# A change to a kernel

A Trainium2 kernel in raw Bass. Each change is traced through the code before it is run; then its result is given, and at the end why.

## The inputs

From the reference program:

~~~python
kernel_name = 'mk_gnn_resnorm_d1_gnn_r32_950bf6'
~~~

The reference program's inputs, by name, type and shape:

~~~text
x: float32 [50000, 128]
src: int32 [50000]
dst: int32 [50000]
edge_attr_3: float32 [50000, 3]
edge_weight: float32 [50000]
L0_gnn_W_up0: float32 [32, 32]
L0_gnn_W_up1: float32 [32, 32]
L0_gnn_mlp_w0: float32 [8, 64]
L0_gnn_mlp_b0: float32 [64]
L0_gnn_mlp_w1: float32 [64, 64]
L0_gnn_mlp_b1: float32 [64]
L0_gnn_mlp_w2: float32 [64, 128]
L0_gnn_mlp_b2: float32 [128]
L0_gnn_W_out0: float32 [64, 32]
L0_gnn_W_out1: float32 [64, 32]
~~~

## The kernel

This version passes the check below. Parts that the changes do not touch are left out, as marked.

~~~python
from contextlib import ExitStack
import concourse.bass as bass
from concourse import mybir
from concourse.alu_op_type import AluOpType as ALU
F32 = mybir.dt.float32
I32 = mybir.dt.int32
ACT = mybir.ActivationFunctionType
AX_X = mybir.AxisListType.X
P = 128
N = 50000
E = 50000
D = 128
MUL = 32
NB = 8
HID = 64
AVG = 16.0
EPS = 1e-5
G = 4
ROWE = G * P
UNITS = -(-E // ROWE)
FULL = E // ROWE
TILES = UNITS * G
PAIRS = UNITS // 2
LAG = 6
RING = 4
SRING = 8
STATS_AFTER = 4
NORM_AFTER = STATS_AFTER + 1
RATE = 3 / 4
FAR = 100.0
DENSE_FROM = 4
SPARE = (G + 1) * P
MIDW = 9 * MUL
ROWS = 13
CHUNK = P * ROWS
CHUNKS = N // CHUNK
REST = N - CHUNKS * CHUNK
PIECE = 625
PIECES = N // PIECE
PIECES_FIRST = 2
ROUNDS = 3
SSTEPS = 5 + 3 * ROUNDS
RSQRT_BITS = float(0x5f3759df)
assert UNITS % 2 == 0 and LAG <= SRING and (UNITS - 2) % SRING == 0 and UNITS <= P and FULL == UNITS - 1 and FULL >= 96
assert NORM_AFTER > STATS_AFTER and NORM_AFTER > RING // 2 and (UNITS - 2) % RING == 0 and CHUNKS % 2 == 0 and PIECES % 2 == 0 and N % PIECE == 0 and REST <= P
def bass_gnn(nc, x, src, dst, edge_vec, edge_len, W_up0, W_up1, w0, b0, w1, b1, w2, b2, W_out0, W_out1, out):
    acc = nc.dram_tensor("acc", (N + SPARE, D), F32, kind="Internal").ap()
    ctx = ExitStack()
    with ctx:
        def sb(name, shape, dt=F32):
            return ctx.enter_context(nc.sbuf_tensor(name, shape, dt))
        def psum(name, shape):
            return ctx.enter_context(nc.psum_tensor(name, shape, F32))
        def sem(name):
            return ctx.enter_context(nc.semaphore(name))
        ident = sb("ident", [P, P])
        backward = sb("backward", [P, P])
        earlier = sb("earlier", [P, P])
        dump_row = sb("dump_row", [P, G], I32)
        dump_rowf = sb("dump_rowf", [P, G])
        zeros = sb("zeros", [P, SPARE // P, D])
        minus_k = sb("minus_k", [P, NB])
        up_raw = sb("up_raw", [P, D])
        up = sb("up", [P, D])
        mlp0_raw = sb("mlp0_raw", [G * NB, 2, 2 * HID])
        mlp0 = sb("mlp0", [G * NB, 2, 2 * HID])
        mlp1 = sb("mlp1", [2 * HID, 2 * HID])
        mlp2 = sb("mlp2", [2 * HID, 2, D])
        start = sb("start", [HID, 2])
        bias0 = sb("bias0", [2 * HID, 1])
# ... lines 71 to 75 left out
        dst_raw = sb("dst_raw", [UNITS, G, P], I32)
        src_rawf = sb("src_rawf", [UNITS, G, P])
        dst_rawf = sb("dst_rawf", [UNITS, G, P])
        len_raw = sb("len_raw", [UNITS, G, P])
        vec_raw = sb("vec_raw", [UNITS, G, P, 3])
        low_raw = sb("low_raw", [UNITS, G])
        high_raw = sb("high_raw", [UNITS, G])
        low = sb("low", [1, UNITS, G])
        high = sb("high", [1, UNITS, G])
        meet = sb("meet", [1, UNITS, G * (G - 1) // 2])
        meet_too = sb("meet_too", [1, UNITS, G * (G - 1) // 2])
        piece_int = sb("piece_int", [1, UNITS], I32)
        pieces = sb("pieces", [1, UNITS])
        meet_unit = sb("meet_unit", [1, UNITS])
        by_index = sb("by_index", [1, PAIRS])
        scatter_orders = sb("scatter_orders", [1, UNITS], I32)
        least = [sb(f"least{k}", [1, 2 * P]) for k in range(2)]
        final_int = sb("final_int", [1, PAIRS], I32)
        rising = sb("rising", [1, PAIRS])
        final = sb("final", [1, 1 + PAIRS])
# ... lines 96 to 101 left out
        index = sb("index", [P, UNITS, 2, G], I32)
        vec_all = sb("vec_all", [P, TILES, 3])
        vec_sq = sb("vec_sq", [P, TILES, 3])
        norm = sb("norm", [P, TILES])
        len_all = sb("len_all", [P, TILES])
        beyond = sb("beyond", [P, TILES])
        len_clip = sb("len_clip", [P, TILES])
        basis_all = sb("basis_all", [P, TILES, NB])
        sender = sb("sender", [P, SRING, G, D])
        basis = sb("basis", [P, 2, G * NB])
# ... lines 112 to 124 left out
        sumT = sb("sumT", [P, 2, G, 2, P])
        msg = sb("msg", [P, RING, G, D])
        total = sb("total", [P, 4, ROWS, D])
        normed = sb("normed", [P, 2, ROWS, D])
# ... lines 129 to 154 left out
        acc_init = [sem(f"acc_init{b}") for b in range(2)]
        spare_rows = sem("spare_rows")
        table_step = sem("table_step")
        scatter_tables = sem("scatter_tables")
        tables = sem("tables")
        dve_pre = sem("dve_pre")
        act_pre = sem("act_pre")
        dump_ready = sem("dump_ready")
        prepared = sem("prepared")
        directions_ready = sem("directions_ready")
        weights = sem("weights")
        zeroed = sem("zeroed")
        index_in = sem("index_in")
        pool_passed = sem("pool_passed")
        sp_passed = sem("sp_passed")
        gathered = [sem(f"gathered{b}") for b in range(2)]
        basis_staged = sem("basis_staged")
        basisT_ps = sem("basisT_ps")
        senderT_ps = sem("senderT_ps")
        dst_ps = sem("dst_ps")
        basisT_ready = sem("basisT_ready")
        senderT_ready = sem("senderT_ready")
        hid0_ps = sem("hid0_ps")
        hid0_ready = sem("hid0_ready")
        hid1_ps = sem("hid1_ps")
# ... lines 180 to 186 left out
        rowf_ready = sem("rowf_ready")
        dve_step = sem("dve_step")
        dve_step_dot = sem("dve_step_dot")
        wts_ready = sem("wts_ready")
        mid_ready = sem("mid_ready")
        sum_ps = [sem(f"sum_ps{r}") for r in range(2)]
        sum_ready = [sem(f"sum_ready{r}") for r in range(2)]
        msg_ps = sem("msg_ps")
        msg_ready = sem("msg_ready")
        scattered = [[sem(f"scattered{b}_{i}") for i in range(G)] for b in range(2)]
        total_in = [sem(f"total_in{b}") for b in range(2)]
        stat_step = sem("stat_step")
        shift_ready = sem("shift_ready")
        stats_ready = sem("stats_ready")
        normed_ready = sem("normed_ready")
        stored = [sem(f"stored{b}") for b in range(2)]
        block = ctx.enter_context(nc.Block())
        WEIGHT_DMAS = 1 + 3 + G + 2 + 2 + 4 + 1 + 4
        def load_edges(engine, arrays):
            for to, v, w in arrays:
                flat = v if w == 1 else v.rearrange("e c -> (e c)")
                rows = to[:, :, :].rearrange("r q p -> r (q p)") if w == 1 else to[:, :, :, :].rearrange("r q p c -> r (q p c)")
                engine.dma_start(rows[0:96, :], flat[0:96 * ROWE * w].rearrange("(r e) -> r e", r=96)
                                 ).then_inc(edges_in, 16)
            engine.wait_ge(cleared, 4)
            for to, v, w in arrays:
                flat = v if w == 1 else v.rearrange("e c -> (e c)")
                rows = to[:, :, :].rearrange("r q p -> r (q p)") if w == 1 else to[:, :, :, :].rearrange("r q p c -> r (q p c)")
                for r0, r1 in ((96, FULL), (FULL, UNITS)):
                    n = (min(E, r1 * ROWE) - r0 * ROWE) * w
                    engine.dma_start(rows[r0:r1, 0:n // (r1 - r0)],
                                     flat[r0 * ROWE * w:r0 * ROWE * w + n].rearrange("(r e) -> r e", r=r1 - r0)
                                     ).then_inc(edges_in, 16)
        def column(v):
            return v.rearrange("(k a) -> k a", a=1)
        def wide(a, axis, n):
            a = a.unsqueeze(axis)
            shape = list(a.shape)
            shape[axis] = n
            return a.broadcast_to(shape)
        def turns(a, w):
            return a.rearrange("p (j w) (q r) -> p w q j r", w=2, r=2)[:, w]
        def row_tiles(a, w):
            return a[:, w:w + 3:2, 0:UNITS].rearrange("p q (j r) -> p q j r", r=2)
        @block.sync
        def _(sp):
            load_edges(sp, [(dst_raw, dst, 1), (vec_raw, edge_vec, 3)])
            sp.wait_ge(zeroed, 1)
            sp.dma_start(acc[N:N + SPARE, :].rearrange("(p k) d -> p k d", p=P), zeros[:, :, :]).then_inc(spare_rows, 16)
            def copy(h, b, waits=True):
                if waits:
                    sp.wait_ge(acc_init[b], 16 * h)
                    sp.sem_inc(sp_passed, 1)
                rows = bass.ds(N - PIECE - (2 * h + b) * PIECE, PIECE)
                to, of = (a[rows, :].rearrange("n d -> (n d)").rearrange("(p f) -> p f", p=P) for a in (acc, x))
                sp.dma_start(to, of).then_inc(acc_init[b], 16)
            for k in range(PIECES_FIRST):
                copy(k // 2, k % 2, waits=k >= 2)
# ... lines 245 to 259 left out
            for h in range(2):
                for k in range(2):
                    w = W_out0 if h == 0 and k == 0 else W_out1
                    sp.dma_start(out_raw[2 * MUL * k:2 * MUL * (k + 1), h, MUL * k:MUL * (k + 1)], w
                                 ).then_inc(loaded, 16)
# ... lines 265 to 270 left out
            def load(h, b):
                c = 2 * h + b
                sp.wait_ge(stats_ready, c + 1)
                sp.wait_ge(normed_ready, c + 1)
                sp.dma_start(total[:, bass.ds(2 * (h % 2) + b, 1), :, :].rearrange("p b r d -> p (b r d)"),
                             acc[bass.ds(N - CHUNK - c * CHUNK, CHUNK), :].rearrange("(p r) d -> p (r d)", p=P)
                             ).then_inc(total_in[b], 16)
            def landed(j):
                for i in range(G):
                    sp.wait_ge(scattered[1][i], 16 * j + 16)
            def store(h, b):
                c = 2 * h + b
                sp.wait_ge(normed_ready, c + 5)
                sp.sem_inc(sp_passed, 1)
                sp.dma_start(out[bass.ds(N - CHUNK - c * CHUNK, CHUNK), :].rearrange("(p r) d -> p (r d)", p=P),
                             normed[:, b, :, :].rearrange("p r d -> p (r d)")).then_inc(stored[b], 16)
            def orders_of(at):
                order = sp.value_load(dense_orders[0:1, bass.ds(at, 1)], min_val=0, max_val=2 * CHUNKS - 2)
                return [(order // 4, b, (order // 2 if b else order) % 2) for b in range(2)]
            def pair(j, stores=True):
                if stores:
                    for h, b, now in orders_of(j + 1):
                        with sp.If(now):
                            store(h, b)
                for h, b, now in orders_of(j + NORM_AFTER):
                    with sp.If(now):
                        landed(j)
                        load(h, b)
            with sp.Fori(0, PAIRS - 1) as j:
                pair(j)
            pair(PAIRS - 1, stores=False)
            landed(PAIRS - 1)
            done = sp.value_load(done_count[0:1, 0:1], min_val=0, max_val=CHUNKS - 1)
            with sp.If(done % 2):
# ... lines 305 to 310 left out
            sp.wait_ge(normed_ready, CHUNKS + 1)
            sp.dma_start(total[0:REST, CHUNKS % 4, 0, :], acc[0:REST, :]).then_inc(total_in[0], 16)
            for b in range(2):
                sp.wait_ge(stored[b], 16 * (CHUNKS // 2 + 2 - b))
        @block.gpsimd
        def _(pool):
# ... lines 317 to 324 left out
            pool.memset(out_raw[:, :, :], 0.0).then_inc(consts, 1)
            for k in range(NB):
                pool.memset(minus_k[:, k:k + 1], float(-k))
            pool.memset(ident[:, :], 0.0)
            pool.memset(backward[:, :], 0.0)
            pool.iota(by_index[:, :], [[1, PAIRS]], base=0, channel_multiplier=0,
                      allow_small_or_imprecise_dtypes=True)
            pool.memset(final[:, :], 0.0)
            pool.memset(dense_orders[:, :], 0)
            for a in least:
                pool.memset(a[:, :], float(N))
            pool.memset(earlier[:, :], 1.0).then_inc(consts, 1)
            pool.wait_ge(consts, 2)
            pool.affine_select(out=ident[:, :], in_=ident[:, :], compare_op=ALU.not_equal, fill=1.0,
                               base=0, pattern=[[-1, P]], channel_multiplier=1).then_inc(consts, 1)
            pool.affine_select(out=backward[:, :], in_=backward[:, :], compare_op=ALU.not_equal, fill=1.0,
                               base=1 - UNITS, pattern=[[1, P]], channel_multiplier=1).then_inc(consts, 1)
            pool.affine_select(out=earlier[:, :], in_=earlier[:, :], compare_op=ALU.is_gt, fill=0.0,
                               base=0, pattern=[[-1, P]], channel_multiplier=1).then_inc(consts, 1)
            def gathers(u):
                if u >= 2:
                    pool.wait_ge(gathered[u % 2], 16 * G * (u // 2))
                if u >= SRING:
                    pool.wait_ge(senderT_ps, u - SRING + 1)
                for i in range(G):
                    pool.indirect_dma_start(sender[:, u % SRING, i, :], None, x,
                                            bass.IndirectOffsetOnAxis(ap=index[:, u, 0, i:i + 1], axis=0)
                                            ).then_inc(gathered[u % 2], 16)
            def scatters(v):
                c = v % 2
                order = pool.value_load(scatter_orders[0:1, v:v + 1], min_val=2, max_val=2 * PIECES - 1)
                pool.wait_ge(acc_init[0], 16 * (order // 4) + 16)
                pool.wait_ge(acc_init[1], 16 * ((order + 2) // 4))
                meets = order % 2
                pool.wait_ge(rows_ready, v + 1)
                pool.wait_ge(msg_ready, v + 1)
                if v >= 1:
                    for i in range(G):
                        pool.wait_ge(scattered[1 - c][i], 16 * ((v + 1) // 2))
                for i in range(G):
                    if i >= 1:
                        if v >= 2:
                            pool.wait_ge(scattered[c][i - 1], 16 * (v // 2) + 16 * meets)
                        else:
                            pool.wait_ge(scattered[c][i - 1], 16)
                    pool.sem_inc(pool_passed, 1)
                    pool.indirect_dma_start(acc, bass.IndirectOffsetOnAxis(ap=index[:, v, 1, i:i + 1], axis=0),
                                            msg[:, v % RING, i, :], None, compute_op=ALU.add
                                            ).then_inc(scattered[c][i], 16)
            pool.wait_ge(index_in, 1)
            for u in range(LAG):
                gathers(u)
            pool.wait_ge(spare_rows, 16)
            pool.wait_ge(scatter_tables, 1)
            for v in range(UNITS):
                if v + LAG < UNITS:
                    gathers(v + LAG)
                scatters(v)
        @block.tensor
        def _(pe):
            pe.wait_ge(consts, 5)
            pe.wait_ge(edges_f32, 1)
            pe.wait_ge(edges_in, 16 * 12)
            for a, to in ((src_rawf, ps_src), (dst_rawf, ps_dst), (len_raw, ps_len)):
                for q in range(G):
                    mm = pe.transpose(to[:, q, 0:UNITS], a[:, q, :], backward[0:UNITS, 0:UNITS])
                mm.then_inc(planes, 1)
            for c, to in enumerate(ps_vec):
                for q in range(G):
                    mm = pe.transpose(to[:, q, 0:UNITS], vec_raw[:, q, :, c], backward[0:UNITS, 0:UNITS])
                mm.then_inc(planes, 1)
            pe.wait_ge(tile_ends, 2)
            for a, to in ((low_raw, ps_low), (high_raw, ps_high)):
                for q in range(G):
                    mm = pe.transpose(to[0:1, q, 0:UNITS], a[:, q:q + 1], backward[0:UNITS, 0:UNITS])
                mm.then_inc(ends_ps, 1)
            pe.wait_ge(weights, 6)
# ... lines 402 to 405 left out
            def turn(u, k):
                b = k % 2
                pe.wait_ge(basis_staged, u + 1)
                if k >= 1:
                    pe.wait_ge(hid1_ready, u)
                pe.transpose(ps_hid[0:G * NB, 2, :], basis[:, b, :], ident[:, :]).then_inc(basisT_ps, 1)
                if k >= 1:
                    pe.wait_ge(same_ready, u)
                for i in range(G):
                    mm = pe.transpose(ps_dst[:, i, :], dst_now[:, b, i:i + 1].broadcast_to([P, P]), ident[:, :])
                mm.then_inc(dst_ps, 1)
                pe.wait_ge(gathered[b], u * (16 * G // 2) + 16 * G - 16 * G * b // 2)
                if k >= 1:
                    pe.wait_ge(senderT_ready, u)
                for i in range(G):
                    mm = pe.transpose(ps_sT[:, P * i:P * (i + 1)], sender[:, k % SRING, i, :], ident[:, :])
                mm.then_inc(senderT_ps, 1)
            def hidden0(u, k):
                b = k % 2
                pe.wait_ge(basisT_ready, u + 1)
                for q in range(2):
                    mm = pe.matmul(ps_hid[:, q, :], mlp0[:, q, :], basisT[:, b, :], start=True, stop=True)
                mm.then_inc(hid0_ps, 1)
            def hidden1(u, k):
                pe.wait_ge(hid0_ready, u + 1)
                pe.matmul(ps_hid[:, 2:4, :], mlp1[:, :], hid0[:, k % 2, :], start=True, stop=True
                          ).then_inc(hid1_ps, 1)
            def project_up(u, k):
                b = k % 2
                pe.wait_ge(senderT_ready, u + 1)
                if k >= 1:
                    pe.wait_ge(up_used, u)
                for i in range(G):
                    mm = pe.matmul(ps_up[:, i, :], senderT[:, b, P * i:P * (i + 1)], up[:, :], start=True, stop=True)
                mm.then_inc(up_ps, 1)
            def radial(u, k):
                b = k % 2
                pe.wait_ge(hid1_ready, u + 1)
                for i in range(G):
                    mm = pe.matmul(ps_wts[:, i, :], hid1[:, b, P * (i // 2):P * (i // 2 + 1)], mlp2[:, i % 2, :],
                                   start=True, stop=True)
                mm.then_inc(wts_ps, 1)
            def sums(v, k, r):
                b = k % 2
                if r == 0:
                    pe.wait_ge(mid_ready, v + 1)
                if k >= 1:
                    pe.wait_ge(sum_ready[r], v)
                for i in range(2):
                    for h in range(2):
                        mm = pe.matmul(ps_sum[r][:, i, h, :], mid[:, b, 2 * r + i, P * h:P * (h + 1)],
                                       same[:, b, 2 * r + i, :], start=True, stop=True)
                mm.then_inc(sum_ps[r], 1)
            def project_out(v, k):
                b = k % 2
                if k >= 1:
                    pe.wait_ge(msg_ready, v)
                for i in range(G):
                    if i % 2 == 0:
                        pe.wait_ge(sum_ready[i // 2], v + 1)
                    for h in range(2):
                        mm = pe.matmul(ps_msg[:, i, 2 * MUL * h:2 * MUL * (h + 1)], sumT[:, b, i, h, :],
                                       outw[:, h, :], start=True, stop=True)
                mm.then_inc(msg_ps, 1)
# ... lines 470 to 490 left out
                    unit(SRING * j + k, SRING + k)
            unit(UNITS - 2, UNITS - 2)
            unit(UNITS - 1, UNITS - 1, following=False)
            unit(UNITS, UNITS, tail=True)
        @block.scalar
        def _(act):
            load_edges(act, [(src_raw, src, 1), (len_raw, edge_len, 1)])
            for b in range(2):
                act.dma_start(start[:, b:b + 1], column(b0)).then_inc(stored[b], 16)
            len_units = len_all[:, :].rearrange("p (v i) -> p v i", i=G)
            vec_units = vec_all[:, :, :].rearrange("p (v i) c -> p v i c", i=G)
            for k, (a, to) in enumerate([(ps_len, len_units)] + [(ps_vec[c], vec_units[:, :, :, c]) for c in range(3)]):
                act.wait_ge(planes, 3 + k)
                for w in range(2):
                    mm = act.copy(turns(to, w), row_tiles(a, w))
                mm.then_inc(act_planes, 1)
            act.wait_ge(dve_pre, 3)
            for k in range(NB):
                mm = act.activation(basis_all[:, :, k], len_clip[:, :], ACT.Square, scale=float(NB - 1),
# ... lines 510 to 519 left out
            for k in range(4):
                for h in range(2):
                    rows = slice(MUL * k, MUL * (k + 1))
                    y = 3 ** 0.5 if k == 2 or (k == 0 and h == 1) else 1.0
                    mm = act.mul(outw[rows, h, :], out_raw[rows, h, :], by * y)
                mm.then_inc(weights, 1)
            def stage(u, k):
                b = k % 2
                act.copy(basis[:, b, :].rearrange("p (i k) -> p i k", k=NB), basis_all[:, bass.ds(u * G, G), :])
                act.copy(dst_now[:, b, :], dst_all[:, bass.ds(u, 1), :].rearrange("p v i -> p (v i)")
                         ).then_inc(basis_staged, 1)
            def sums_out(v, k, r):
                b = k % 2
                act.wait_ge(sum_ps[r], v + 1)
                act.copy(sumT[:, b, 2 * r:2 * r + 2, :, :], ps_sum[r][:, :, :, :]).then_inc(sum_ready[r], 1)
            def msg_out(v, k):
                b = k % 2
                act.wait_ge(msg_ps, v + 1)
                slot = bass.ds(v % RING, 1)
                if k >= RING:
                    for i in range(G):
                        act.wait_ge(scattered[b][i], 8 * (v - b) - 8 * RING + 16)
                act.copy(msg[:, slot, :, 0:MUL].rearrange("p s i k -> p (s i) k"), ps_msg[:, :, 0:MUL])
                act.copy(msg[:, slot, :, MUL:D].rearrange("p s i (k c) -> p (s i) c k", c=3),
                         ps_msg[:, :, MUL:D].rearrange("p i (c k) -> p i c k", c=3)).then_inc(msg_ready, 1)
            def turned(u, k, stage_next=True):
                b = k % 2
                act.wait_ge(basisT_ps, u + 1)
                act.copy(basisT[:, b, :], ps_hid[0:G * NB, 2, :]).then_inc(basisT_ready, 1)
                act.wait_ge(senderT_ps, u + 1)
                act.copy(senderT[:, b, :], ps_sT[:, :]).then_inc(senderT_ready, 1)
                if stage_next:
                    stage(u + 2, k)
            def silu0(u, k):
                act.wait_ge(hid0_ps, u + 1)
                act.activation(hid0[:, k % 2, :], ps_hid[:, 0:2, :].rearrange("p q e -> p (q e)"), ACT.Silu,
                               bias=bias0[:, :]).then_inc(hid0_ready, 1)
# ... lines 557 to 578 left out
            def normalise(h, b, part, rows=ROWS, parts=P, store=False):
                c = 2 * h + b
                if part == 0:
                    act.wait_ge(shift_ready, c + 1)
                    act.wait_ge(stored[b], 16 * h + 16)
                quarter = bass.ds(2 * (h % 2) + b, 1)
                half = (rows + 1) // 2
                for r in (range(half, rows) if part else range(half)):
                    mm = act.activation(normed[0:parts, b, r, :],
                                        total[0:parts, quarter, r, :].rearrange("p b d -> p (b d)"), ACT.Identity,
                                        scale=rstd[0:parts, b, r:r + 1], bias=shift[0:parts, b, r:r + 1])
                if part == 0 and rows > 1:
                    return
                mm.then_inc(normed_ready, 1)
                if not store:
                    return
                act.wait_ge(normed_ready, c + 5)
                if parts == P:
                    to = out[bass.ds(N - CHUNK - c * CHUNK, CHUNK), :].rearrange("(p r) d -> p (r d)", p=P)
                    act.dma_start(to, normed[:, b, :, :].rearrange("p r d -> p (r d)")).then_inc(stored[b], 16)
                else:
                    act.dma_start(out[0:parts, :], normed[0:parts, b, 0, :]).then_inc(stored[b], 16)
            def pair(j, k):
                order = act.value_load(dense_orders[0:1, bass.ds(j, 1)], min_val=0, max_val=2 * CHUNKS - 2)
                for part in range(2):
                    def dense():
                        for b in range(2):
                            with act.If((order // 2 if b else order) % 2):
                                normalise(order // 4, b, part)
                    unit(2 * j + part, k + part, meanwhile=dense)
            stage(0, 0)
            stage(1, 1)
            turned(0, 0)
            first = RING // 2 + 1
            for u in range(2 * first):
                unit(u, u)
# ... lines 615 to 623 left out
                    normalise(done // 2, 1, part, store=True)
            with act.If(CHUNKS - 1 - done):
                with act.Fori((done + 1) // 2, CHUNKS // 2) as h:
                    for b in range(2):
                        for part in range(2):
                            normalise(h, b, part, store=True)
            normalise(CHUNKS // 2, 0, 0, 1, REST, store=True)
        @block.vector
        def _(dve):
            dve.memset(zeros[:, :, :], 0.0).then_inc(zeroed, 1)
            dve.wait_ge(edges_in, 16 * 12)
            dve.tensor_copy(src_rawf[:, :, :], src_raw[:, :, :])
            dve.tensor_copy(dst_rawf[:, :, :], dst_raw[:, :, :]).then_inc(edges_f32, 1)
            dve.wait_ge(edges_f32, 1)
            dve.tensor_reduce(low_raw[:, :], dst_rawf[:, :, :], AX_X, ALU.min).then_inc(tile_ends, 1)
            dve.tensor_reduce(high_raw[:, :], dst_rawf[:, :, :], AX_X, ALU.max).then_inc(tile_ends, 1)
            dve.wait_ge(planes, 1)
            for w in range(2):
                mm = dve.tensor_copy(turns(index[:, 0:UNITS, 0, :], w), row_tiles(ps_src, w))
# ... lines 643 to 647 left out
            for w in range(2):
                dve.tensor_scalar(turns(low[:, :, :], w), row_tiles(ps_high[0:1, :, :], w), -1.0, float(N - 1),
                                  ALU.mult, ALU.add)
                mm = dve.tensor_scalar(turns(high[:, :, :], w), row_tiles(ps_low[0:1, :, :], w), -1.0, float(N - 1),
                                       ALU.mult, ALU.add)
            mm.then_inc(prepared, 1)
            dve.wait_ge(act_planes, 4)
# ... lines 655 to 659 left out
            dve.wait_ge(act_planes, 4)
            dve.tensor_scalar(len_clip[:, :], len_all[:, :], 0.0, 1.0, ALU.max, ALU.min).then_inc(dve_pre, 1)
            dve.tensor_scalar(beyond[:, :], len_all[:, :], 1.0, FAR, ALU.is_gt, ALU.mult).then_inc(dve_pre, 1)
            dve.wait_ge(dve_pre, 2)
            dve.tensor_tensor(len_clip[:, :], len_clip[:, :], beyond[:, :], ALU.add).then_inc(dve_pre, 1)
            dve.tensor_tensor(vec_sq[:, :, :], vec_all[:, :, :], vec_all[:, :, :], ALU.mult).then_inc(dve_pre, 1)
            dve.wait_ge(dve_pre, 4)
            dve.tensor_reduce(norm[:, :], vec_sq[:, :, :], AX_X, ALU.add).then_inc(dve_pre, 1)
            def directions():
                dve.wait_ge(act_pre, 3)
                dve.tensor_scalar(norm[:, :], norm[:, :], 1e-12, None, ALU.add).then_inc(dve_pre, 1)
                dve.wait_ge(dve_pre, 6)
                dve.reciprocal(norm[:, :], norm[:, :]).then_inc(dve_pre, 1)
                dve.wait_ge(dve_pre, 7)
                dve.tensor_tensor(vec_all[:, :, :], vec_all[:, :, :], wide(norm[:, :], 2, 3), ALU.mult
                                  ).then_inc(directions_ready, 1)
                dve.wait_ge(directions_ready, 1)
            steps = [0]
            def link(ins):
                steps[0] += 1
                ins.then_inc(table_step, 1)
                dve.wait_ge(table_step, steps[0])
            def make_scatter_orders():
                at = 0
                for apart in range(1, G):
                    n = G - apart
                    dve.tensor_tensor(meet[:, :, at:at + n], high[:, :, 0:n], low[:, :, apart:G], ALU.is_ge)
                    mm = dve.tensor_tensor(meet_too[:, :, at:at + n], high[:, :, apart:G], low[:, :, 0:n], ALU.is_ge)
                    at += n
                link(mm)
                link(dve.tensor_tensor(meet[:, :, :], meet[:, :, :], meet_too[:, :, :], ALU.mult))
                link(dve.tensor_reduce(meet_unit[:, :], meet[:, :, :], AX_X, ALU.max))
                link(dve.tensor_reduce(pieces[:, :], high[:, :, :], AX_X, ALU.max))
                link(dve.tensor_scalar(piece_int[:, :], pieces[:, :], -(PIECE - 1) / 2, 1.0 / PIECE, ALU.add, ALU.mult))
                link(dve.tensor_copy(pieces[:, :], piece_int[:, :]))
                link(dve.tensor_scalar(pieces[:, :], pieces[:, :], 1.0, float(PIECES - 1), ALU.max, ALU.min))
                dve.scalar_tensor_tensor(out=scatter_orders[:, :], in0=pieces[:, :], scalar=2.0, in1=meet_unit[:, :],
                                         op0=ALU.mult, op1=ALU.add).then_inc(scatter_tables, 1)
            def make_dense_orders():
                link(dve.tensor_reduce(least[0][:, 0:UNITS], low[:, :, :], AX_X, ALU.min))
                link(dve.tensor_copy(least[1][:, 0:UNITS], least[0][:, 1:UNITS + 1]))
                now, reach = 1, 1
                link(dve.tensor_scalar(least[0][:, 0:UNITS], least[1][:, 0:UNITS], float(N), None, ALU.min))
                now = 0
                while reach < UNITS:
                    link(dve.tensor_tensor(least[1 - now][:, 0:UNITS], least[now][:, 0:UNITS],
                                           least[now][:, reach:UNITS + reach], ALU.min))
                    now, reach = 1 - now, 2 * reach
                by_pair = least[now][:, 0:UNITS].rearrange("p (j b) -> p j b", b=2)[:, :, 1]
                link(dve.tensor_scalar(final_int[:, :], by_pair, -(CHUNK - 1) / 2, 1.0 / CHUNK, ALU.add, ALU.mult))
                link(dve.tensor_copy(rising[:, :], final_int[:, :]))
                link(dve.tensor_scalar(rising[:, :], rising[:, :], float(CHUNKS - 1), None, ALU.min))
                link(dve.memset(rising[:, 0:DENSE_FROM], 0.0))
                link(dve.scalar_tensor_tensor(out=least[0][:, P:P + PAIRS], in0=by_index[:, :], scalar=-RATE,
                                              in1=rising[:, :], op0=ALU.mult, op1=ALU.add))
                now, reach = 0, 1
                while reach < PAIRS:
                    link(dve.tensor_tensor(least[1 - now][:, P:P + PAIRS], least[now][:, P:P + PAIRS],
                                           least[now][:, P - reach:P + PAIRS - reach], ALU.min))
                    now, reach = 1 - now, 2 * reach
                link(dve.scalar_tensor_tensor(out=least[now][:, P:P + PAIRS], in0=by_index[:, :], scalar=RATE,
                                              in1=least[now][:, P:P + PAIRS], op0=ALU.mult, op1=ALU.add))
                link(dve.tensor_scalar(final_int[:, :], least[now][:, P:P + PAIRS], -0.4, None, ALU.add))
                link(dve.tensor_copy(final[:, 1:1 + PAIRS], final_int[:, :]))
                for k, after in enumerate((0, STATS_AFTER, NORM_AFTER)):
                    dve.tensor_copy(done_count[:, k:k + 1], final[:, PAIRS - after:PAIRS - after + 1])
                link(dve.tensor_tensor(fresh[:, :], final[:, 1:1 + PAIRS], final[:, 0:PAIRS], ALU.subtract))
                link(dve.tensor_scalar(rising[:, :], final[:, 1:1 + PAIRS], -1.0, 0.0, ALU.add, ALU.max))
                link(dve.tensor_scalar(final_int[:, :], rising[:, :], -0.5, 0.5, ALU.add, ALU.mult))
                link(dve.tensor_copy(half_chunk[:, :], final_int[:, :]))
                link(dve.scalar_tensor_tensor(out=rising[:, :], in0=half_chunk[:, :], scalar=-2.0, in1=rising[:, :],
                                              op0=ALU.mult, op1=ALU.add))
                link(dve.scalar_tensor_tensor(out=fresh[:, :], in0=rising[:, :], scalar=1.0, in1=fresh[:, :],
                                              op0=ALU.add, op1=ALU.mult))
                dve.scalar_tensor_tensor(out=dense_orders[:, NORM_AFTER:NORM_AFTER + PAIRS], in0=half_chunk[:, :],
                                         scalar=4.0, in1=fresh[:, :], op0=ALU.mult, op1=ALU.add).then_inc(tables, 1)
                dve.wait_ge(tables, 1)
            make_scatter_orders()
            dve.wait_ge(loaded, 16 * WEIGHT_DMAS)
            def equal_receivers(u, k):
                b = k % 2
                dst_col = dst_all[:, bass.ds(u, 1), :].rearrange("p v i -> p (v i)")
                dve.wait_ge(dst_ps, u + 1)
                if k >= 2:
# ... lines 744 to 747 left out
                for i in range(G):
                    mm = dve.tensor_tensor_reduce(junk[:, b, i, :], same[:, b, i, :], earlier[:, :], 1.0, 0.0,
                                                  ALU.mult, ALU.add, count[:, b, i:i + 1])
                mm.then_inc(counted, 1)
            def receiver_rows(u, k, step):
                b = k % 2
                if step == 0:
                    dve.wait_ge(counted, u + 1)
                    dve.scalar_tensor_tensor(out=rowf[:, b, :], in0=count[:, b, :], scalar=1.0,
                                             in1=gap_all[:, bass.ds(u, 1), :].rearrange("p v i -> p (v i)"),
                                             op0=ALU.min, op1=ALU.mult).then_inc(rowf_ready, 1)
                else:
                    dve.wait_ge(rowf_ready, u + 1)
                    dve.tensor_tensor(index[:, bass.ds(u, 1), 1, :].rearrange("p s i -> p (s i)"),
                                      rowf[:, b, :], dst_all[:, bass.ds(u, 1), :].rearrange("p v i -> p (v i)"),
                                      ALU.add).then_inc(rows_ready, 1)
            def products(u, k):
                b = k % 2
                y = vec_all[:, bass.ds(u * G, G), :]
                w, md = wts[:, b, :, :], mid[:, b, :, :]
                s, v = ps_up[:, :, 0:MUL], ps_up[:, :, MUL:D].rearrange("p i (c k) -> p i c k", c=3)
                pairs = md[:, :, 0:8 * MUL].rearrange("p i (c k) -> p i c k", c=4)
                pj = proj[:, b, :, :].rearrange("p i (c k) -> p i c k", c=3)
                dve.wait_ge(up_ps, u + 1)
                dve.tensor_tensor(pj, v, wide(y, 3, MUL), ALU.mult).then_inc(dve_step, 1)
                receiver_rows(u, k, 0)
                dve.wait_ge(dve_step, 2 * u + 1)
                dve.tensor_reduce(dot[:, b, :, :], pj.rearrange("p i c k -> p i k c"), AX_X, ALU.add
                                  ).then_inc(dve_step_dot, 1)
                receiver_rows(u, k, 1)
                dve.wait_ge(wts_ps, u + 1)
                dve.tensor_tensor(w, ps_wts[:, :, :], wide(bias2[:, :], 1, G), ALU.add).then_inc(wts_ready, 1)
                dve.wait_ge(wts_ready, u + 1)
                dve.tensor_tensor(md[:, :, 8 * MUL:9 * MUL], w[:, :, MUL:2 * MUL], s, ALU.mult
                                  ).then_inc(dve_step, 1)
                dve.tensor_tensor(md[:, :, 0:MUL], w[:, :, 0:MUL], s, ALU.mult)
# ... lines 784 to 791 left out
            def unit(u, k, following=True):
                products(u, k)
                if following:
                    equal_receivers(u + 1, k + 1)
            def moments(h, b, rows=ROWS, parts=P):
                c = 2 * h + b
                quarter = bass.ds(2 * (h % 2) + b, 1)
                dve.wait_ge(total_in[b], 16 * h + 16)
                for r in range(rows):
                    mm = dve.bn_stats(stats[0:parts, r, :], total[0:parts, quarter, r, :].rearrange("p b d -> p (b d)"))
                mm.then_inc(stats_ready, 1)
            def statistics(h, b, rows=ROWS, parts=P):
# ... lines 804 to 814 left out
                dve.scalar_tensor_tensor(out=gs, in0=hg, scalar=0.25, in1=hg, op0=ALU.mult, op1=ALU.mult)
                dve.tensor_scalar(vr, vr, 1.0 / D, EPS, ALU.mult, ALU.add).then_inc(stat_step, 1)
                dve.wait_ge(stat_step, step + 2)
                dve.tensor_tensor(vr, vr, gs, ALU.add).then_inc(stat_step, 1)
# ... lines 819 to 821 left out
                dve.wait_ge(normed_ready, c + 3)
                dve.tensor_scalar(rs.bitcast(I32), bt, -1.0, RSQRT_BITS, ALU.mult, ALU.add).then_inc(stat_step, 1)
                for k in range(ROUNDS):
                    dve.wait_ge(stat_step, step + 5 + 3 * k)
                    dve.tensor_tensor(gs, rs, rs, ALU.mult).then_inc(stat_step, 1)
                    dve.wait_ge(stat_step, step + 6 + 3 * k)
                    dve.scalar_tensor_tensor(out=gs, in0=gs, scalar=-0.5, in1=vr, op0=ALU.mult, op1=ALU.mult
# ... lines 829 to 835 left out
            def pair(j, k, last=False):
                order = dve.value_load(dense_orders[0:1, bass.ds(j + NORM_AFTER - STATS_AFTER, 1)], min_val=0,
                                       max_val=2 * CHUNKS - 2)
                for part in range(2):
                    unit(2 * j + part, k + part, following=part == 0 or not last)
                    for b in range(2):
                        with dve.If((order // 2 if b else order) % 2):
                            (statistics if part else moments)(order // 4, b)
# ... lines 844 to 862 left out
_INS = ['x', 'src', 'dst', 'edge_attr_3', 'edge_weight', 'L0_gnn_W_up0', 'L0_gnn_W_up1', 'L0_gnn_mlp_w0',
        'L0_gnn_mlp_b0', 'L0_gnn_mlp_w1', 'L0_gnn_mlp_b1', 'L0_gnn_mlp_w2', 'L0_gnn_mlp_b2', 'L0_gnn_W_out0',
        'L0_gnn_W_out1']
def kernel(**inputs):
# ... lines 867 to 872 left out
    for name in _INS:
        a = _np.ascontiguousarray(inputs[name])
        arrays[f"in_{name}_dram"] = a
        args.append(nc.dram_tensor(f"in_{name}_dram", a.shape, _mybir.dt.from_np(a.dtype), kind="ExternalInput").ap())
    args.append(nc.dram_tensor("out_0_dram", (N, D), F32, kind="ExternalOutput").ap())
# ... lines 878 to 881 left out
~~~

## The check

Each version is built for the chip and then run in the instruction-level simulator with its race detector on. The run must end, and the outputs must be finite and agree with the reference within bounds. A version can fail by a data race, a semaphore race, a deadlock, NaN or inf, wrong values, a read of memory that it has not written, or a refusal by the build. The simulator fills memory that was never written with NaN and refuses most reads of bytes that still belong to an earlier tile.

## Change 1, to the kernel above

~~~diff
--- before.py
+++ after.py
@@ -82,8 +82,8 @@
         high_raw = sb("high_raw", [UNITS, G])
         low = sb("low", [1, UNITS, G])
         high = sb("high", [1, UNITS, G])
-        meet = sb("meet", [1, UNITS, G * (G - 1) // 2])
-        meet_too = sb("meet_too", [1, UNITS, G * (G - 1) // 2])
+        meet = sb("meet", [1, 2, TILES])
+        meet_too = sb("meet_too", [1, 2, TILES])
         piece_int = sb("piece_int", [1, UNITS], I32)
         pieces = sb("pieces", [1, UNITS])
         meet_unit = sb("meet_unit", [1, UNITS])
@@ -167,7 +167,7 @@
         index_in = sem("index_in")
         pool_passed = sem("pool_passed")
         sp_passed = sem("sp_passed")
-        gathered = [sem(f"gathered{b}") for b in range(2)]
+        gathered = [[sem(f"gathered{b}_{i}") for i in range(G)] for b in range(2)]
         basis_staged = sem("basis_staged")
         basisT_ps = sem("basisT_ps")
         senderT_ps = sem("senderT_ps")
@@ -193,7 +193,7 @@
         sum_ready = [sem(f"sum_ready{r}") for r in range(2)]
         msg_ps = sem("msg_ps")
         msg_ready = sem("msg_ready")
-        scattered = [[sem(f"scattered{b}_{i}") for i in range(G)] for b in range(2)]
+        slot_done = [[sem(f"slot_done{b}_{i}") for i in range(G)] for b in range(2)]
         total_in = [sem(f"total_in{b}") for b in range(2)]
         stat_step = sem("stat_step")
         shift_ready = sem("shift_ready")
@@ -225,7 +225,7 @@
             shape[axis] = n
             return a.broadcast_to(shape)
         def turns(a, w):
-            return a.rearrange("p (j w) (q r) -> p w q j r", w=2, r=2)[:, w]
+            return a.rearrange("p (j w) (r q) -> p w q j r", w=2, r=2)[:, w]
         def row_tiles(a, w):
             return a[:, w:w + 3:2, 0:UNITS].rearrange("p q (j r) -> p q j r", r=2)
         @block.sync
@@ -277,7 +277,7 @@
                              ).then_inc(total_in[b], 16)
             def landed(j):
                 for i in range(G):
-                    sp.wait_ge(scattered[1][i], 16 * j + 16)
+                    sp.wait_ge(slot_done[1][i], 16 * j + 32)
             def store(h, b):
                 c = 2 * h + b
                 sp.wait_ge(normed_ready, c + 5)
@@ -331,6 +331,7 @@
                       allow_small_or_imprecise_dtypes=True)
             pool.memset(final[:, :], 0.0)
             pool.memset(dense_orders[:, :], 0)
+            pool.memset(meet[:, :, :], 0.0)
             for a in least:
                 pool.memset(a[:, :], float(N))
             pool.memset(earlier[:, :], 1.0).then_inc(consts, 1)
@@ -341,36 +342,38 @@
                                base=1 - UNITS, pattern=[[1, P]], channel_multiplier=1).then_inc(consts, 1)
             pool.affine_select(out=earlier[:, :], in_=earlier[:, :], compare_op=ALU.is_gt, fill=0.0,
                                base=0, pattern=[[-1, P]], channel_multiplier=1).then_inc(consts, 1)
+            def landed(n):
+                return slot_done[n // G % 2][n % G], 16 * (n // G // 2) + 32
+            def here(u, i):
+                return (slot_done[u][i], 16) if u < 2 else (gathered[u % 2][i], 16 * (u // 2))
             def gathers(u):
-                if u >= 2:
-                    pool.wait_ge(gathered[u % 2], 16 * G * (u // 2))
                 if u >= SRING:
                     pool.wait_ge(senderT_ps, u - SRING + 1)
                 for i in range(G):
+                    if u >= 1:
+                        pool.wait_ge(*here(u - 1, i))
                     pool.indirect_dma_start(sender[:, u % SRING, i, :], None, x,
                                             bass.IndirectOffsetOnAxis(ap=index[:, u, 0, i:i + 1], axis=0)
-                                            ).then_inc(gathered[u % 2], 16)
+                                            ).then_inc(here(u, i)[0], 16)
             def scatters(v):
-                c = v % 2
                 order = pool.value_load(scatter_orders[0:1, v:v + 1], min_val=2, max_val=2 * PIECES - 1)
                 pool.wait_ge(acc_init[0], 16 * (order // 4) + 16)
                 pool.wait_ge(acc_init[1], 16 * ((order + 2) // 4))
                 meets = order % 2
                 pool.wait_ge(rows_ready, v + 1)
                 pool.wait_ge(msg_ready, v + 1)
-                if v >= 1:
-                    for i in range(G):
-                        pool.wait_ge(scattered[1 - c][i], 16 * ((v + 1) // 2))
                 for i in range(G):
-                    if i >= 1:
-                        if v >= 2:
-                            pool.wait_ge(scattered[c][i - 1], 16 * (v // 2) + 16 * meets)
-                        else:
-                            pool.wait_ge(scattered[c][i - 1], 16)
+                    n = G * v + i
+                    if n >= 3:
+                        pool.wait_ge(*landed(n - 3))
+                    for of in (n - 2, n - 1) if i == 0 else (n - 1,):
+                        if of >= 0:
+                            to, count_after = landed(of)
+                            pool.wait_ge(to, count_after - 16 + 16 * meets)
                     pool.sem_inc(pool_passed, 1)
                     pool.indirect_dma_start(acc, bass.IndirectOffsetOnAxis(ap=index[:, v, 1, i:i + 1], axis=0),
                                             msg[:, v % RING, i, :], None, compute_op=ALU.add
-                                            ).then_inc(scattered[c][i], 16)
+                                            ).then_inc(slot_done[v % 2][i], 16)
             pool.wait_ge(index_in, 1)
             for u in range(LAG):
                 gathers(u)
@@ -414,10 +417,13 @@
                 for i in range(G):
                     mm = pe.transpose(ps_dst[:, i, :], dst_now[:, b, i:i + 1].broadcast_to([P, P]), ident[:, :])
                 mm.then_inc(dst_ps, 1)
-                pe.wait_ge(gathered[b], u * (16 * G // 2) + 16 * G - 16 * G * b // 2)
                 if k >= 1:
                     pe.wait_ge(senderT_ready, u)
                 for i in range(G):
+                    if k < 2:
+                        pe.wait_ge(slot_done[b][i], 16)
+                    else:
+                        pe.wait_ge(gathered[b][i], 8 * (u - b))
                     mm = pe.transpose(ps_sT[:, P * i:P * (i + 1)], sender[:, k % SRING, i, :], ident[:, :])
                 mm.then_inc(senderT_ps, 1)
             def hidden0(u, k):
@@ -538,7 +544,7 @@
                 slot = bass.ds(v % RING, 1)
                 if k >= RING:
                     for i in range(G):
-                        act.wait_ge(scattered[b][i], 8 * (v - b) - 8 * RING + 16)
+                        act.wait_ge(slot_done[b][i], 8 * (v - b) - 8 * RING + 32)
                 act.copy(msg[:, slot, :, 0:MUL].rearrange("p s i k -> p (s i) k"), ps_msg[:, :, 0:MUL])
                 act.copy(msg[:, slot, :, MUL:D].rearrange("p s i (k c) -> p (s i) c k", c=3),
                          ps_msg[:, :, MUL:D].rearrange("p i (c k) -> p i c k", c=3)).then_inc(msg_ready, 1)
@@ -680,15 +686,18 @@
                 ins.then_inc(table_step, 1)
                 dve.wait_ge(table_step, steps[0])
             def make_scatter_orders():
-                at = 0
-                for apart in range(1, G):
-                    n = G - apart
-                    dve.tensor_tensor(meet[:, :, at:at + n], high[:, :, 0:n], low[:, :, apart:G], ALU.is_ge)
-                    mm = dve.tensor_tensor(meet_too[:, :, at:at + n], high[:, :, apart:G], low[:, :, 0:n], ALU.is_ge)
-                    at += n
+                lo, hi = (a[:, :, :].rearrange("p v i -> p (v i)") for a in (low, high))
+                for apart in range(1, 3):
+                    n = TILES - apart
+                    dve.tensor_tensor(meet[:, apart - 1, apart:TILES], hi[:, 0:n], lo[:, apart:TILES], ALU.is_ge)
+                    mm = dve.tensor_tensor(meet_too[:, apart - 1, apart:TILES], hi[:, apart:TILES], lo[:, 0:n], ALU.is_ge)
                 link(mm)
-                link(dve.tensor_tensor(meet[:, :, :], meet[:, :, :], meet_too[:, :, :], ALU.mult))
-                link(dve.tensor_reduce(meet_unit[:, :], meet[:, :, :], AX_X, ALU.max))
+                for apart in range(1, 3):
+                    mm = dve.tensor_tensor(meet[:, apart - 1, apart:TILES], meet[:, apart - 1, apart:TILES],
+                                           meet_too[:, apart - 1, apart:TILES], ALU.mult)
+                link(mm)
+                link(dve.tensor_tensor(meet[:, 0, :], meet[:, 0, :], meet[:, 1, :], ALU.max))
+                link(dve.tensor_reduce(meet_unit[:, :], meet[:, 0, :].rearrange("p (v i) -> p v i", i=G), AX_X, ALU.max))
                 link(dve.tensor_reduce(pieces[:, :], high[:, :, :], AX_X, ALU.max))
                 link(dve.tensor_scalar(piece_int[:, :], pieces[:, :], -(PIECE - 1) / 2, 1.0 / PIECE, ALU.add, ALU.mult))
                 link(dve.tensor_copy(pieces[:, :], piece_int[:, :]))
~~~

### Trace

1. Hunks in order.
 - `meet` and `meet_too` go from `[1, UNITS, 6]` to `[1, 2, TILES]`.
 - `gathered` goes from 2 semaphores to 2x4.
 - `scattered` is renamed `slot_done`.
 - `turns` splits the slot axis as `(r q)` instead of `(q r)`.
 - SP `landed` waits for `16 * j + 32`.
 - Pool zeroes `meet`.
 - `gathers` waits per slot on the previous unit, and units 0 and 1 signal on `slot_done`.
 - `scatters` waits on tile n-3 always, and on n-1 and n-2 by `meets`.
 - PE waits per tile for its gather.
 - ACT's `msg_out` threshold gains 16.
 - `make_scatter_orders` compares each tile with the two before it across units.

2. Sizes: UNITS = 98, TILES = 392, PAIRS = 49. Each meet buffer goes from 588 to 784 floats, 2352 to 3136 bytes, so the two add 1568 bytes. The full SBUF total cannot be formed because declarations are left out; the growth is small. Semaphores grow by 6, and the printed names come to fewer than the 256 on the core, of which some are reserved.

3. Does `turns` still move matching data? `row_tiles(a, w)` yields [p, q, j, r], tile w+2q of column 2j+r. The destination is now unit 2j+w, slot 2r+q, instead of 2q+r. The set of tiles in each unit is the same; only slot order changes. The index's source half, length, vector, `low` and `high` use the same helper in printed lines. The lines filling `dst_all` and `gap_all` are left out; the helper itself changed, so a call to it there changes alike. Per-unit maxima and minima, hence piece and chunk orders, are unaffected.

4. Counts of `slot_done[b][i]`. Gather u = b adds the first 16. Scatter v then brings it to 16 + 16*(v//2 + 1) = 16*(v//2) + 32, which is what `landed(n)` returns for v = n//4. For v=0: 32; v=1: 32; v=2: 48; v=97: 16*48+32 = 800. SP's wait for pair j on bank 1 is 16j+32: j=0 gives 32, j=48 gives 800. ACT's wait for v=4, b=0 is 32-32+32 = 32, scatter 0 complete; v=5, b=1 is also 32; v=97 is 768-32+32 = 768, and scatter 93 gives 16*46+32 = 768. All agree with RING = 4.

5. Can two increments be in flight on one `slot_done` semaphore and mix, as the skill's DMA page warns? The gather for u=0 must complete before gather 1 of that slot is issued, by `pool.wait_ge(*here(u - 1, i))`; the gather for u=1 before gather 2. Both precede scatters, since LAG = 6. Scatter n and scatter n-8 share a semaphore; n-8 is complete long before n, because n-5 was issued only after `landed(n - 8)`. One DMA per semaphore at a time, so the question closes.

6. The same for `gathered[b][i]`. Unit 2 makes it 16, unit 4 makes it 32; `here(u)` gives 16*(u//2): u=2 gives 16, u=3 gives 16, u=97 gives 768. Gather u waits for u-1, and u-1 waited for u-2, the previous user. PE's `8 * (u - b)` gives 16 at u=2, 16 at u=3, 768 at u=97. For k = 0 and 1 it waits `slot_done[b][i]` at 16. Can a scatter meet that wait instead? Scatter v needs `msg_ready` v+1, which follows PE's transposes for unit v, so no scatter on bank b precedes it.

7. Is sender reuse still guarded? `pool.wait_ge(senderT_ps, u - SRING + 1)` stays ahead of the DMA; gather 8, issued at v=2, needs only turn 0. The `here(u - 1, i)` waits depend only on earlier gathers, so they add no cycle with the scatters.

8. Ordering of scatters. Tile n waits on n-3 before issue. Tile n-1 had waited on n-4 and n-2 on n-5, in Pool's program order, so everything up to n-3 is complete at issue, and only n-1 and n-2 can be in flight. First trips: n=0 has no predecessor; n=1 waits `slot_done[0][0]` for 16+16*meets; n=3 waits for tile 0 at 32. At n=4, i=0, tile 1 must be done, and tiles 2 and 3 are waited for conditionally. For i=1 the n-2 tile was already waited for at the previous slot. With meets = 0 the threshold is the count before that scatter, already reached, so it never blocks.

9. Does `meets` cover every pair that may overlap? `meet[:, 0, n]` tests n against n-1, `meet[:, 1, n]` against n-2, both with crossed `is_ge` on closed ranges, over the flat (v i) axis, so unit boundaries are included. The product keeps true overlaps, max joins the two distances, and the reduce over i=G gives one flag per unit. Tile n's flag belongs to the unit whose waits use it.

10. Are dump rows disjoint now that units overlap? `dump_row` is `[P, G]` with SPARE holding G+1 blocks, so its shape separates slots; its fill is left out. Equal slots are 4 tiles apart, and tile n-4 is complete by step 8. Three consecutive tiles have distinct slots even across a unit boundary. The fill of padding receivers is left out too; ranges are taken from `dst_rawf`, so such rows enter the test.

11. Does `landed(j)` still prove even units done? It waits for tiles 8j+4 to 8j+7. Tile 8j+6 was issued after 8j+3 completed, and 8j+5 after 8j+2. Hence all of unit 2j is in before `load`. The tail's `landed(PAIRS - 1)` covers tile 391 the same way.

12. Unwritten bytes in `meet`? `meet[0,0]`, `meet[1,0]` and `meet[1,1]` are never written by DVE; Pool's memset covers them. It precedes the `earlier` memset, whose increment Pool waits for at `consts` 2. PE needs `consts` 5 before the `planes` that DVE waits on, so the memset is ordered before DVE's writes. `meet_too` is read only from `apart` on, where it was written.

13. DVE chain: both compares are followed by `link`, the products by `link`, then the in-place max by `link`, then the reduce by `link`. The unlinked first instruction of each pair has a disjoint destination and precedes the linked one on a strict FIFO queue. The max writes the element it reads at the same position. Operands are SBUF fp32 on one partition: [1,391], [1,390], [1,392], and reduce input [1,98,4] to [1,98]. All are legal for VectorE.

14. WAR on `msg`: ACT's waits cover all four slots of the scatter RING units back, by step 4. `acc_init`, `rows_ready` and `msg_ready` waits remain ahead of each scatter.

15. Forecast: no fault is found. The riskiest access is scatter n in flight beside n-1 and n-2 across units on `acc`; `pool.wait_ge(*landed(n - 3))` together with the two-distance `meet` closes it. Remaining doubt lies in the left-out `dst_all`, `gap_all`, dump-row and padding lines.

Verdict before the run: it passes the check (chance of passing: 88 in 100).

### Result

The version passed the check. It also gave the right result on a Trainium2 chip.

## Why change 1 passed

A near version failed with a semaphore race:

~~~text
SemaphoreRace: Pool (I-582) waits for semaphore $125 gathered0 >= 16, which can be met by Pool (I-570) (incremented it to 16) and also by Pool (I-579) (incremented it to 64): on hardware the wait may pass after either.
~~~

From that version to this one (the hunks that bear on the fault; 9 others are left out):

~~~diff
--- before.py
+++ after.py
@@ -168,5 +168,5 @@
         pool_passed = sem("pool_passed")
         sp_passed = sem("sp_passed")
-        gathered = [sem(f"gathered{b}") for b in range(2)]
+        gathered = [[sem(f"gathered{b}_{i}") for i in range(G)] for b in range(2)]
         basis_staged = sem("basis_staged")
         basisT_ps = sem("basisT_ps")
@@ -344,5 +344,7 @@
                                base=0, pattern=[[-1, P]], channel_multiplier=1).then_inc(consts, 1)
             def landed(n):
-                return scattered[n // G % 2][n % G], 16 * (n // G // 2) + 32
+                return slot_done[n // G % 2][n % G], 16 * (n // G // 2) + 32
+            def here(u, i):
+                return (slot_done[u][i], 16) if u < 2 else (gathered[u % 2][i], 16 * (u // 2))
             def gathers(u):
                 if u >= SRING:
@@ -350,8 +352,8 @@
                 for i in range(G):
                     if u >= 1:
-                        pool.wait_ge(gathered[(u - 1) % 2], 16 * G * ((u - 1) // 2) + 16 * (i + 1))
+                        pool.wait_ge(*here(u - 1, i))
                     pool.indirect_dma_start(sender[:, u % SRING, i, :], None, x,
                                             bass.IndirectOffsetOnAxis(ap=index[:, u, 0, i:i + 1], axis=0)
-                                            ).then_inc(gathered[u % 2], 16)
+                                            ).then_inc(here(u, i)[0], 16)
             def scatters(v):
                 order = pool.value_load(scatter_orders[0:1, v:v + 1], min_val=2, max_val=2 * PIECES - 1)
@@ -419,8 +418,11 @@
                     mm = pe.transpose(ps_dst[:, i, :], dst_now[:, b, i:i + 1].broadcast_to([P, P]), ident[:, :])
                 mm.then_inc(dst_ps, 1)
-                pe.wait_ge(gathered[b], u * (16 * G // 2) + 16 * G - 16 * G * b // 2)
                 if k >= 1:
                     pe.wait_ge(senderT_ready, u)
                 for i in range(G):
+                    if k < 2:
+                        pe.wait_ge(slot_done[b][i], 16)
+                    else:
+                        pe.wait_ge(gathered[b][i], 8 * (u - b))
                     mm = pe.transpose(ps_sT[:, P * i:P * (i + 1)], sender[:, k % SRING, i, :], ident[:, :])
                 mm.then_inc(senderT_ps, 1)
~~~

The version holds because every counted gather wait now has one possible DMA behind it. The near version made unit 1's first gather wait for `gathered[(u - 1) % 2]` at `16 * G * ((u - 1) // 2) + 16 * (i + 1)`, which is 16, while unit 0's four gathers all added to `gathered0`. The message says that 16 can come from I-570, which took the count to 16, or from I-579, which took it to 64. I-579 is likely unit 0's fourth gather, since 4 x 16 = 64. An intermediate count does not name the gather that landed.

Here `here(u, i)` gives each slot its own semaphore, and `pool.wait_ge(*here(u - 1, i))` lets only one gather per semaphore be in flight. Sharing `slot_done` with units 0 and 1 is safe: PE's wait for 16 precedes any scatter of that bank, because scatters need `msg_ready`.

The old kernel also shared one semaphore among four gathers, but it waited only for whole-unit totals such as `16 * G * (u // 2)`, which all four must supply.

The rule comes from the message; the Trainium skill's DMA page agrees: one semaphore per in-flight slot.

The trace in hindsight. The forecast was right. Steps 5 and 6 decided it: they ask whether two DMAs can mix on one semaphore and close it with `here(u - 1, i)`. Step 15 instead named the scatters on `acc` as riskiest; the near run broke on the gathers.

Step 13 is false in "both compares are followed by `link`" and "first instruction of each pair": the loop issues four compares and links only the fourth, so three are unlinked. Their destinations are disjoint, so the conclusion stands. Step 12 is false in saying that DVE never writes `meet[0,0]`: the in-place max over `meet[:, 0, :]` writes it. That max reads the element first, so the memset is still what makes the read valid.

These numbers recount correctly: 1568 bytes, 800, 768. Steps 3 and 10 rested on left-out fills of `dst_all`, `gap_all` and the dump rows, step 10 partly on a guess from the shape of `dump_row`; the simulator and chip results settle these for this input.

To carry over. When a per-stream DMA wait is split into per-tile waits, check that each increment that an intermediate threshold does not count is ordered after the wait or after the increments that it counts. Several DMAs in flight on one semaphore with no such order support only a wait for their full total.
